# A change to a kernel

A Trainium2 kernel in raw Bass. Each change is traced through the code before it is run; then its result is given, and at the end why.

## The inputs

From the reference program:

~~~python
kernel_name = 'mk_prb_d1_jaxref_r4_63e233'
~~~

The reference program's inputs, by name, type and shape:

~~~text
L0_attn_hidden_states: float32 [8, 1024, 256]
L0_attn_Wq: float32 [256, 256]
L0_attn_Wk: float32 [256, 256]
L0_attn_Wv: float32 [256, 256]
L0_attn_Wo: float32 [256, 256]
L0_ffn_wqkv: float32 [2, 256, 1536]
L0_ffn_q_scale: float32 [2, 64]
L0_ffn_k_scale: float32 [2, 64]
L0_ffn_wo: float32 [2, 512, 256]
L0_ffn_ln_g: float32 [2, 256]
L0_ffn_ln_b: float32 [2, 256]
L0_ffn_w1: float32 [2, 256, 1364]
L0_ffn_b1: float32 [2, 1364]
L0_ffn_w2: float32 [2, 682, 256]
L0_ffn_b2: float32 [2, 256]
~~~

## The kernel

This version passes the check below. Parts that the changes do not touch are left out, as marked.

~~~python
from contextlib import ExitStack
import numpy as np
import concourse.bass as bass
from concourse import mybir
F32 = mybir.dt.float32
BF16 = mybir.dt.bfloat16
ALU = mybir.AluOpType
ACT = mybir.ActivationFunctionType
AX = mybir.AxisListType.X
P = 128
DIM = 256
KC = DIM // P
TILES = 8
SEQ = P * TILES
TH, TD = 16, 16
GROUPS, GH = 4, 4
VP = 32
VALUES = (slice(0, TD), slice(TD, VP))
# ... lines 19 to 24 stand in the diff
HID = 682
FB = 6
FLAST = HID - (FB - 1) * P
GATE_ROW = 64
HALF = P // 2
BAND = P + HALF
FULL = (FB - 1) * P
ENDS = GATE_ROW + FLAST
# ... lines 33 to 41 stand in the diff
            return ctx.enter_context(nc.sbuf_tensor(name, shape, dt))
        def sem(name):
            return ctx.enter_context(nc.semaphore("t_" + name))
        ps = ctx.enter_context(nc.psum_tensor("t_ps", [P, 8, 512], F32))
        RING = 3
        wqk_s = sb("wqk_s", [P, KC, 512])
        wv_s = sb("wv_s", [P, KC, TH * TD])
        wo_s = sb("two_s", [P, GROUPS // 2, DIM])
        causal_s = sb("causal_s", [P, 2 * P])
        earlier_s = sb("earlier_s", [TILES, TILES])
        eps_s = sb("eps_s", [P, 2])
# ... lines 53 to 58 stand in the diff
        xsum = sb("xsum", [P, KC, TILES])
        st = sb("t_st", [P, TILES, 6])
        mv = sb("t_mv", [P, TILES, 2])
# ... lines 62 to 68 stand in the diff
        weights = sb("weights", [P, RING * GH, 512])
        bsum = sb("bsum", [TILES, TH, VP])
        before = sb("before", [P, GROUPS, TILES])
        yT = sb("yT", [P, GROUPS, SEQ])
        den = sb("den", [P, SEQ])
        den_flat = sb("den_flat", [P, GH * SEQ // P])
# ... lines 75 to 80 stand in the diff
        var_ready = sem("var_ready")
        rstd_ready = sem("rstd_ready")
        xn_ready = sem("xn_ready")
# ... lines 84 to 89 left out
        high = sem("high")
        rest_ready = sem("rest_ready")
        mid = sem("mid")
# ... lines 93 to 98 stand in the diff
        before_ps = sem("before_ps")
        before_ready = sem("before_ready")
        score_ps = sem("score_ps")
        squared = sem("squared")
        diag = sem("diag")
        pv_done = sem("pv_done")
# ... lines 105 to 108 left out
        spread = sem("spread")
        y_group = sem("y_group")
        y_pair = sem("y_pair")
        den_ready = sem("den_ready")
        rden_ready = sem("rden_ready")
        y_tile = sem("y_tile")
        y_ready = sem("y_ready")
# ... lines 116 to 128 stand in the diff
            return 2 + 2 * (n % RING)
        def block_bank(m):
            return (4, 5, 2, 3)[m % 4]
        def by_parity(heads, odd):
            return heads.rearrange("p (a o h) d -> p a o h d", o=2, h=GH)[:, :, odd]
# ... lines 134 to 137 left out
        def _(sp):
            def load(b):
                sp.dma_start(xs[:, :, :], x[b].rearrange("(t p) d -> p t d", p=P)).then_inc(x_in, 16)
            def invert(b, g):
                i, row = b * (GROUPS - 1) + g, ONE[g % 2]
                sp.wait_ge(yT_ready, 2 * (b * GROUPS + g) + 2)
                sp.dma_start(den_flat[:, :], yT[row:P:VP, g, :]).then_inc(den_in, 16)
                sp.wait_ge(den_inverse, i + 1)
                if g >= 1:
                    sp.wait_ge(y_group, i)
                sp.dma_start(den[row:P:VP, :], den_flat[:, :]).then_inc(den_out, 16)
            def store_xn(b):
                sp.wait_ge(xn_ready, b * TILES + TILES)
                sp.dma_start(xn_d[b].rearrange("(t p) d -> p t d", p=P), xn[:, :, :]).then_inc(stored, 16)
            def store_xnT(b):
                sp.wait_ge(xnT_ready, b * TILES + TILES)
                sp.dma_start(xnT_d[b].rearrange("c p t -> p c t"), xnT[:, :, :]).then_inc(xnT_stored, 16)
            def store_attn(b):
                sp.wait_ge(ao_ready, b * TILES + TILES)
                sp.dma_start(attn_d[b].rearrange("(t p) d -> p t d", p=P), ao[:, :, :]).then_inc(stored if b + 1 < B else last_stored, 16)
            def store_parts(b, m):
                a, row, col = block_rows(m)
                if b >= 1 and m in (0, BLOCKS // 2):
                    for i in range(2):
                        sp.wait_ge(qkT_in[i], 16 * 2 * SLOTS * (2 * b))
                sp.wait_ge(low, b * BLOCKS + m + 1)
                sp.dma_start(parts_d[a, :, row:row + P, col:col + 512].rearrange("s r n -> r s n"), parts[:, m % PARTS, :, :])\
# ... lines 165 to 171 stand in the diff
                        sp.dma_start(qkT[g % 2][i * TD:(i + 1) * TD, a, :, :],
                                     parts_d[a, part, g * GH * TD:(g + 1) * GH * TD, :].rearrange("(h d) n -> d h n", d=TD))\
                            .then_inc(qkT_in[g % 2], 16)
            def heads(b):
                if b == 0:
                    sp.wait_ge(ones_set, 6 + 2 * TH)
# ... lines 178 to 190 left out
            for b in range(B):
# ... lines 192 to 202 left out
                if b < len(later):
                    sp.dma_start(*later[b]).then_inc(later_in, 16)
            sp.wait_ge(stored, 16 * (2 * B - 1))
            sp.wait_ge(xnT_stored, 16 * B)
        @block.gpsimd
        def _(pool):
# ... lines 209 to 214 stand in the diff
            pool.wait_ge(ones_set, 5)
            for h in range(TH):
                one = ONE[h // GH % 2]
                g.memset(vals[:, :, h, one:one + 1], 1.0).then_inc(ones_set, 1)
                g.memset(bsum[:, h, one:one + 1], float(P)).then_inc(ones_set, 1)
            g.memset(xnT[:, :, 0:1], 0.0).then_inc(ones_set, 1)
            def root(b):
                pool.wait_ge(var_ready, b + 1)
                g.tensor_tensor(rstd[:, :], ve[:, :], mhalf[:, :], ALU.pow).then_inc(rstd_ready, 1)
            def split(b):
# ... lines 225 to 243 stand in the diff
        def _(dve):
            v = nc.vector
# ... lines 246 to 256 left out
            def layer_norm(b, t):
# ... lines 258 to 261 left out
                v.tensor_scalar(xn[:, t, :], xs[:, t, :], mv[:, t, 0:1], rstd[:, t:t + 1],
                                ALU.subtract, ALU.mult).then_inc(xn_ready, 1)
            def invert_den(b, g):
                dve.wait_ge(den_in, 16 * (b * (GROUPS - 1) + g + 1))
                v.reciprocal(den_flat[:, :], den_flat[:, :]).then_inc(den_inverse, 1)
            def spread_den(b, g):
                dve.wait_ge(den_out, 16 * (b * (GROUPS - 1) + g + 1))
                v.stream_shuffle(den[:, :], den[:, :], [ONE[g % 2]] * 32).then_inc(spread, 1)
                dve.wait_ge(spread, 2 * (b * (GROUPS - 1) + g) + 1)
                v.tensor_scalar_mul(den[:, :], den[:, :], keep_s[:, g % 2:g % 2 + 1]).then_inc(spread, 1)
            def normalise(b, t):
                g, cols = GROUPS - 1, slice(t * P, (t + 1) * P)
                i, odd = b * TILES + t, g % 2
                if t == 0:
                    dve.wait_ge(yT_ready, 2 * (b * GROUPS + GROUPS))
                    dve.wait_ge(y_group, b * (GROUPS - 1) + g)
                else:
                    dve.wait_ge(y_tile, i)
                v.stream_shuffle(den[:, cols], yT[:, g, cols], [ONE[odd]] * 32).then_inc(den_ready, 1)
                dve.wait_ge(den_ready, i + 1)
                v.reciprocal(den[:, cols], den[:, cols]).then_inc(rden_ready, 1)
                dve.wait_ge(rden_ready, i + 1)
                v.scalar_tensor_tensor(yT[:, g, cols], yT[:, g, cols], keep_s[:, odd:odd + 1], den[:, cols], ALU.mult, ALU.mult)\
                    .then_inc(y_tile, 1)
                dve.wait_ge(y_tile, i + 1)
                v.tensor_tensor(yT[:, g, cols], yT[:, g - 1, cols], yT[:, g, cols], ALU.add).then_inc(y_ready, 1)
            def subtract_high(b, m):
                dve.wait_ge(high, b * BLOCKS + m + 1)
                if b >= 1 or m >= 2:
                    dve.wait_ge(low, b * BLOCKS + m - 1)
                v.tensor_tensor(rest[:, m % 2, :], ps[:, block_bank(m), :], parts[:, m % PARTS, 0, :], ALU.subtract).then_inc(rest_ready, 1)
            def project(b, last=None):
# ... lines 294 to 299 left out
                v.reduce_sum(xsum[:, :, :], xnT[:, :, 1:].rearrange("p c (t n) -> p c t n", n=P), AX).then_inc(xsum_ready, 1)
                if last is not None:
                    normalise(last, 3)
                for m in range(BLOCKS // 2, BLOCKS):
                    if last is not None:
                        normalise(last, m)
                    subtract_high(b, m)
            def attention(b, following):
                def add_before(g, half):
# ... lines 309 to 326 stand in the diff
                        add_before(g - 1, 1)
# ... lines 328 to 334 stand in the diff
                                tile_stats(following, t)
                        if g == 1:
                            variances(following)
                        if g % 2 and b >= len(later):
                            scale_tables((b - len(later)) * 2 + g // 2)
# ... lines 340 to 356 stand in the diff
                    dve.wait_ge(later_in, 16 * len(later))
                for t in range(2 * quarter, 2 * quarter + 2):
                    for l in range(LAYERS):
                        v.tensor_tensor(rot[:, t, l].rearrange("p a b d -> p (a b d)"), rot[:, t, l].rearrange("p a b d -> p (a b d)"),
                                        qks_s[:, l].rearrange("p a b d -> p (a b d)"), ALU.mult)
# ... lines 362 to 368 left out
            for b in range(B - 1):
                attention(b, b + 1)
                project(b + 1, b)
            attention(B - 1, None)
            for t in range(TILES):
                normalise(B - 1, t)
        @block.scalar
# ... lines 376 to 381 stand in the diff
                    act.wait_ge(xnT_stored, 16 * b)
                act.wait_ge(xnT_ps, b * TILES + t + 1)
                a.activation(xnT[:, :, 1 + t * P:1 + (t + 1) * P], ps[:, 2 + t % 2, 0:KC * P].rearrange("p (c n) -> p c n", c=KC),
# ... lines 385 to 390 stand in the diff
                last.then_inc(v_ready, 1)
            def copy_out(b, t):
                if t == 0 and b == B - 1:
                    act.wait_ge(stored, 16 * (2 * b + 1))
                elif t == 0:
                    act.wait_ge(stored, 16 * (2 * b + 2))
                act.wait_ge(ao_ps, b * TILES + t + 1)
# ... lines 398 to 403 stand in the diff
                    act.wait_ge(parts_out[0], 16 * (BLOCKS // 2) * (b + 1))
                act.wait_ge(qk_ps, b * BLOCKS + m + 1)
                a.activation(parts[:, m % PARTS, 0, :], ps[:, block_bank(m), :], ACT.Copy).then_inc(high, 1)
            def copy_mid(b, m):
                act.wait_ge(rest_ready, b * BLOCKS + m + 1)
                a.activation(parts[:, m % PARTS, 1, :], rest[:, m % 2, :], ACT.Copy).then_inc(mid, 1)
# ... lines 410 to 415 left out
            def copy_before(b):
                if b >= 1:
                    act.wait_ge(yT_ready, 2 * b * GROUPS)
# ... lines 419 to 424 left out
            def project(b, last=None):
# ... lines 426 to 446 left out
                copy_mid(b, BLOCKS - 1)
                if last is not None:
# ... lines 449 to 463 stand in the diff
                project(b + 1, b)
            attention(B - 1)
            for t in range(TILES):
                copy_out(B - 1, t)
        @block.tensor
        def _(pe):
            mm, tr = nc.tensor.matmul, nc.tensor.transpose
            pe.wait_ge(const_in, CONST_IN)
            def x_T(b, t):
# ... lines 473 to 475 left out
                for c in range(KC):
                    last = tr(ps[:, 2 + t % 2, c * P:(c + 1) * P], xn[:, t, c * P:(c + 1) * P], id_s[:, :])
                last.then_inc(xnT_ps, 1)
            def values(b, t):
                pe.wait_ge(xnT_ready, b * TILES + t + 1)
                if t >= 2:
# ... lines 482 to 487 stand in the diff
                f = a * TH * TD + row
                pe.wait_ge(xnT_ready, b * TILES + TILES)
                if m >= 4:
                    pe.wait_ge(rest_ready, b * BLOCKS + m - 3)
                for c in range(KC):
                    last = mm(ps[:, block_bank(m), :], wqk_s[:, c, f:f + P], xnT[:, c, 1 + col:1 + col + 512], start=(c == 0), stop=(c == KC - 1))
                last.then_inc(qk_ps, 1)
            def out_project(b, t):
                if t == 0:
                    pe.wait_ge(y_pair, b + 1)
# ... lines 498 to 515 left out
            def project(b, last_b=None):
# ... lines 517 to 530 left out
                    if last_b is not None:
                        out_project(last_b, m - 4)
                if last_b is not None:
# ... lines 534 to 585 stand in the diff
                project(b + 1, b)
# ... lines 587 to 597 stand in the diff
    with ExitStack() as ctx:
        def sb(name, shape, dt=F32):
            return ctx.enter_context(nc.sbuf_tensor(name, shape, dt))
        def sem(name):
            return ctx.enter_context(nc.semaphore("f_" + name))
# ... lines 603 to 606 left out
        ps = ctx.enter_context(nc.psum_tensor("f_ps", [P, 8, 512], F32))
# ... lines 608 to 694 left out
        score_ps = sem("score_ps")
# ... lines 696 to 724 left out
        MIDDLE, OWN, OLDEST, NEWEST = range(4)
        ROUNDS = PAIRS * TILES
        SLOTS = 4 * ROUNDS
# ... lines 728 to 760 left out
        def _(sp):
# ... lines 762 to 770 left out
            def load_residual(s, it):
                if s == 1 and it == ROUNDS - TILES:
                    sp.wait_ge(last_stored, 16)
# ... lines 774 to 780 left out
            def keep_k(step):
                n, s, l, it = step
                sp.wait_ge(score_ps, 4 * n + 4)
# ... lines 784 to 831 left out
            sp.dma_start(wo_s[:, :, :, :], wo).then_inc(wo_in, 16)
# ... lines 833 to 905 left out
        def _(dve):
# ... lines 907 to 914 left out
            def squares(step, a, sq_ready, normed, summed, done):
# ... lines 916 to 951 left out
            def normalise(step, q):
                n, s, l, it = step
                four = slice(4 * q, 4 * q + 4)
                dve.wait_ge(exped, 4 * n + 2 * q + 2)
                v.reciprocal(rsum[:, four], psum[:, four]).then_inc(rsum_ready, 1)
                dve.wait_ge(rsum_ready, 2 * n + q + 1)
                for h in range(4 * q, 4 * q + 4):
                    last = v.tensor_scalar_mul(chances(h), chances(h), rsum[:, h:h + 1])
                    if h % 2:
                        last.then_inc(prob, 1)
# ... lines 962 to 1048 left out
        def _(act):
# ... lines 1050 to 1082 left out
            def copy_qT(step):
                n, s, l, it = step
                act.wait_ge(qT_ps, n + 1)
                a.activation(qT[:, :, :], ps[:, QT, :].rearrange("p (c n) -> p c n", n=P), ACT.Copy).then_inc(qT_ready, 1)
# ... lines 1087 to 1093 left out
            def copy_pT(step):
                n, s, l, it = step
                for i in range(3):
                    act.wait_ge(pT_ps, 3 * n + i + 1)
                    a.activation(pT[:, 4 * i:4 * i + 4, :].rearrange("p a n -> p (a n)"), ps[:, i, :], ACT.Copy).then_inc(pT_ready, 1)
            def copy_oT(step):
                n, s, l, it = step
                act.wait_ge(oT_ps, n + 1)
                a.activation(oT[:, :, :].rearrange("p (z y) n -> p y z n", y=2),
                             ps[:, OT:OT + 2, 0:2 * P].rearrange("p y (z n) -> p y z n", n=P), ACT.Copy).then_inc(oT_ready, 1)
            def gelus(step):
# ... lines 1105 to 1107 left out
                for j in range(FB):
                    if j % 2 == 0:
                        act.wait_ge(up_ps, 3 * n + j // 2 + 1)
                    if j < FB - 1:
                        last = a.activation(act_u[:, j, :], ps[:, UP[j // 2], (j % 2) * 256 + P:(j % 2) * 256 + 2 * P], ACT.Gelu,
                                            bias=b1_s[:, l, 1, j:j + 1])
                    else:
                        last = a.activation(act_u[0:FLAST, j, :], ps[GATE_ROW:GATE_ROW + FLAST, UP[j // 2], 256:256 + P], ACT.Gelu,
                                            bias=b1_s[GATE_ROW:GATE_ROW + FLAST, l, 1, j:j + 1])
# ... lines 1117 to 1146 left out
        def _(pe):
            mm, tr = nc.tensor.matmul, nc.tensor.transpose
            def x_T(step):
# ... lines 1150 to 1154 left out
                tr(ps[:, XT, P:2 * P], xmid[s][:, it % 2, 0:P], id_s[:, :]).then_inc(xT_ps, 1)
# ... lines 1156 to 1173 left out
            def scores(step, att, ffn, p):
                n, s, l, it = step
                if p == 0 and n == 0:
                    pe.wait_ge(zeroed, ZEROED)
                if p == 0:
                    pe.wait_ge(kT_ready, n + 1)
                    pe.wait_ge(qT_ready, n + 1)
                if p == 0 and not att and some(n):
                    pe.wait_ge(pT_ready, 3 * n)
                if p == 2 and ffn:
                    pe.wait_ge(x2_ready, ffn[0] + 1)
                for k in range(2):
                    middle, corner = k * 256 + k * HALF, k * 256 + (1 - k) * P
                    for q in (p, p + 1):
                        h = PAIRS_OF_HEADS[q][k]
                        r = slice(h % 2 * HD, h % 2 * HD + HD)
                        for half in range(2):
                            rows = slice(half * HALF, half * HALF + HALF)
                            mm(ps[rows, SCORES[q], middle:middle + P], qT[r, h // 2, rows], kT[s][l][r, h // 2, HALF:HALF + P],
                               start=True, stop=True)
                    for q in (p, p + 1):
                        h = PAIRS_OF_HEADS[q][k]
                        r = slice(h % 2 * HD, h % 2 * HD + HD)
                        for half in range(2):
                            rows = slice(half * HALF, half * HALF + HALF)
                            last = mm(ps[rows, SCORES[q], corner:corner + HALF], qT[r, h // 2, rows],
                                      kT[s][l][r, h // 2, half * BAND:half * BAND + HALF], start=True, stop=True)
                        if k == 1:
                            last.then_inc(score_ps, 1)
# ... lines 1203 to 1214 left out
            def attend(step):
                n, s, l, it = step
                pe.wait_ge(v_ready, n + 1)
                pe.wait_ge(v_placed[s][l], 32 * it + 32)
                def place_of(h):
                    return slice(h % 2 * HD, h % 2 * HD + HD), OT + h // 2 % 2, h // 4 * P
                for h in range(HEADS):
                    if h in (0, 2):
                        pe.wait_ge(pT_ready, 3 * n + h // 2 + 1)
                    part, bank, c = place_of(h)
                    mm(ps[part, bank, c:c + P], vw[s][l][:, MIDDLE, h * HD:(h + 1) * HD], pT[:, h, :], start=(h < 4), stop=False,
                       skip_group_check=True)
                pe.wait_ge(pT_ready, 3 * n + 3)
                for four in range(2):
                    for half in range(2):
                        for k in range(4):
                            h = 4 * four + (0, 2, 1, 3)[k]
                            part, bank, c = place_of(h)
                            r = slice(h // 2 % 2 * HALF, h // 2 % 2 * HALF + HALF)
                            vals = OLDEST if half == 0 else NEWEST if h // 2 % 2 == 0 else OWN
                            last = mm(ps[part, bank, c + half * HALF:c + half * HALF + HALF], vw[s][l][r, vals, h * HD:(h + 1) * HD],
                                      pT[r, HEADS + 2 * four + h % 2, half * HALF:half * HALF + HALF], start=False, stop=(half == 1),
                                      skip_group_check=True)
                last.then_inc(oT_ps, 1)
# ... lines 1239 to 1313 left out
def transformer_constants():
    half = np.arange(0, HD, 2, dtype=np.float32)
# ... lines 1316 to 1333 left out
def program(nc, B, d, xn_d, attn_d, parts_d, xnT_d, out):
    with ExitStack() as ctx:
        wqkv_s = ctx.enter_context(nc.sbuf_tensor("wqkv_s", [P, LAYERS, KC, 3 * INNER], F32))
        id_s = ctx.enter_context(nc.sbuf_tensor("id_s", [P, P], F32))
        ao = ctx.enter_context(nc.sbuf_tensor("ao", [P, TILES, DIM], F32))
        rot = ctx.enter_context(nc.sbuf_tensor("rot", [P, TILES, LAYERS, 2, 2, HD], F32))
        qks_s = ctx.enter_context(nc.sbuf_tensor("qks_s", [P, LAYERS, 2, 2, HD], F32))
        masks_s = ctx.enter_context(nc.sbuf_tensor("masks_s", [P, 2, 2 * P + 1], F32))
        last_stored = ctx.enter_context(nc.semaphore("last_stored"))
# ... lines 1343 to 1349 stand in the diff
    return w.reshape(-1, P, w.shape[-1]).transpose(1, 0, 2)
def kernel(**inputs):
    import concourse.bacc as _bacc
    from concourse.bass_utils import run_bass_kernel_spmd as _run
    a = {k: np.asarray(v) for k, v in inputs.items()}
    x = a["L0_attn_hidden_states"]
    B = x.shape[0]
# ... lines 1357 to 1372 left out
    arrays = {
# ... lines 1374 to 1380 left out
        "b1": b1.reshape(LAYERS, 2, FB, P).transpose(3, 0, 1, 2),
        "w2": w2.reshape(LAYERS, FB, P, DIM).transpose(2, 0, 1, 3),
        "ln": ln.reshape(LAYERS, 2, KC, P).transpose(3, 0, 1, 2),
        "scales": scales,
        "ident": np.eye(P, dtype=np.float32),
# ... lines 1386 to 1391 stand in the diff
    nc = _bacc.Bacc("TRN2", target_bir_lowering=False, num_devices=1)
    d = {k[:-5]: nc.dram_tensor(k, v.shape, mybir.dt.from_np(v.dtype), kind="ExternalInput").ap() for k, v in arrays.items()}
    out = nc.dram_tensor("out_dram", x.shape, F32, kind="ExternalOutput").ap()
    xn_d = nc.dram_tensor("xn_dram", x.shape, F32).ap()
    attn_d = nc.dram_tensor("attn_dram", x.shape, F32).ap()
    parts_d = nc.dram_tensor("parts_dram", (2, 3, TH * TD, SEQ), BF16).ap()
    xnT_d = nc.dram_tensor("xnT_dram", (B, KC, P, 1 + SEQ), F32).ap()
    program(nc, B, d, xn_d, attn_d, parts_d, xnT_d, out)
    return _run(nc, [arrays], core_ids=[0]).results[0]["out_dram"]
~~~

## The check

Each version is built for the chip and then run in the instruction-level simulator with its race detector on. The run must end, and the outputs must be finite and agree with the reference within bounds. A version can fail by a data race, a semaphore race, a deadlock, NaN or inf, wrong values, a read of memory that it has not written, or a refusal by the build. The simulator fills memory that was never written with NaN and refuses most reads of bytes that still belong to an earlier tile. The race detector takes semaphore waits and drains, with what follows from them, as order. Queue order serves between TensorE's matmuls and transposes, except in the row-tile case below; on another engine it does not order a compute instruction's write after an earlier compute instruction's read, whatever the distance. It also counts as data races, when nothing orders them, two engines on one PSUM bank and 32-partition quadrant, reads included; two matmuls from different row tiles of one tiling mode into one bank and quadrant; and two Pool instructions in which different Q7 cores both read or both write the same 16 partitions, the cores being counted from each operand's start partition. A wait on an engine's compute instruction covers its earlier compute instructions. Most reads of SBUF or PSUM bytes last written under another tensor's name are refused, padding included.

## Change 1, to the kernel above

~~~diff
--- before.py
+++ after.py
@@ -19,6 +19,10 @@
 ONE = (TD, 0)
 SLOTS = 6
 SW = SLOTS * TD
+PAST = TILES // 2
+FORMS = P + VP
+PAIRS_IJ = [(i, j) for i in range(TD) for j in range(i + 1, TD)]
+ROW_PAIRS, ROW_SQUARES, ROW_LINEAR, ROW_ONE = 0, len(PAIRS_IJ), len(PAIRS_IJ) + TD, len(PAIRS_IJ) + 2 * TD
 TEPS = 32 * 1e-12
 LAYERS, HEADS, HD = 2, 8, 64
 INNER = HEADS * HD
@@ -33,9 +37,8 @@
 UPW = 2 * FULL + ENDS
 LN_EPS = 1e-5
 Q_SLOTS, K_SLOTS = (0, 0, 0, 1, 1, 2), (0, 1, 2, 0, 1, 0)
-STEPS = [[(0, 0, 0)], [(0, 1, 0)], [(1, 0, P), (3, 0, 0)], [(1, 1, 0)], [(2, 0, 2 * P), (6, 1, 0)], [(2, 1, 0)], [(3, 1, 0)], [(4, 1, 0)],
-         [(5, 1, P), (7, 1, 0)]]
-def taylor_block(nc, B, x, wqk, wv, wo, ident, causal, earlier, eps_rows, keep_rows, later, xn_d, attn_d, parts_d, xnT_d,
+STEPS = [[(0, 0, 0)], [(4, 1, 0)], [(1, 0, P), (3, 0, 0)], [(2, 0, 2 * P), (6, 1, 0)], [(5, 1, P), (7, 1, 0)]]
+def taylor_block(nc, B, x, wqk, wv, wo, ident, causal, earlier, eps_rows, keep_rows, forms, own_head, later, xn_d, attn_d, parts_d, xnT_d,
                  id_s, ao, rot, qks_s, last_stored):
     with ExitStack() as ctx:
         def sb(name, shape, dt=F32):
@@ -53,6 +56,11 @@
         keep_s = sb("keep_s", [P, 2])
         four_s = sb("four_s", [P, 1])
         mhalf = sb("mhalf", [P, TILES])
+        forms_s = sb("forms_s", [SW, FORMS], BF16)
+        own_s = sb("own_s", [P, P + 1])
+        zero_s = sb("zero_s", [P, 1])
+        krows = sb("krows", [P, GROUPS, PAST, GH, TD])
+        ksum = sb("ksum", [P, PAST * GH])
         xs = sb("xs", [P, TILES, DIM])
         xn = sb("xn", [P, TILES, DIM])
         xnT = sb("xnT", [P, KC, 1 + SEQ])
@@ -62,7 +70,15 @@
         ve = sb("t_ve", [P, TILES])
         rstd = sb("t_rstd", [P, TILES])
         PARTS = 6
-        parts = sb("parts", [P, PARTS, 3, 512], BF16)
+        shared = sb("shared", [P, PARTS, 3, 256])
+        parts = shared[:, :, :, :].bitcast(BF16)
+        space = shared[:, 2:6].rearrange("p a s n -> p (a s n)")
+        psi = space[:, 0:PAST * GH * FORMS].rearrange("p (th f) -> p th f", f=FORMS)
+        rest_w = space[:, PAST * GH * FORMS:PAST * GH * FORMS + 512]
+        small = shared[:, 0].rearrange("p s n -> p (s n)")
+        state_T = small[:, 0:FORMS]
+        state_main = small[:, FORMS:FORMS + P]
+        state_rest = small[:, FORMS + P:FORMS + 2 * P]
         rest = sb("rest", [P, 2, 512])
         vals = sb("vals", [P, TILES, TH, VP])
         qkT = [sb(f"qkT{i}", [SW, 2, GH, SEQ], BF16) for i in range(2)]
@@ -75,6 +91,7 @@
         const_in = sem("const_in")
         later_in = sem("later_in")
         ones_set = sem("ones_set")
+        forms_set = sem("forms_set")
         x_in = sem("x_in")
         stored = sem("stored")
         stats = sem("stats")
@@ -93,6 +110,14 @@
         low = sem("low")
         parts_out = [sem(f"parts_out{i}") for i in range(2)]
         qkT_in = [sem(f"qkT_in{i}") for i in range(2)]
+        krows_ready = sem("krows_ready")
+        pairs_ready = sem("pairs_ready")
+        ksum_ready = sem("ksum_ready")
+        psi_rest = sem("psi_rest")
+        state_ps = sem("state_ps")
+        state_kept = sem("state_kept")
+        turned_ps = sem("turned_ps")
+        state_ready = sem("state_ready")
         xsum_ready = sem("xsum_ready")
         bsum_ps = sem("bsum_ps")
         bsum_ready = sem("bsum_ready")
@@ -116,13 +141,21 @@
         ao_ps = sem("ao_ps")
         ao_ready = sem("ao_ready")
         consts = [(wqk_s[:, :, :], wqk), (wv_s[:, :, :], wv), (wo_s[:, :, :], wo), (id_s[:, :], ident),
-                  (causal_s[:, :], causal), (earlier_s[:, :], earlier), (eps_s[:, :], eps_rows), (keep_s[:, :], keep_rows)]
+                  (causal_s[:, :], causal), (earlier_s[:, :], earlier), (eps_s[:, :], eps_rows), (keep_s[:, :], keep_rows),
+                  (rest[0:SW, 0, 0:FORMS], forms), (own_s[:, :], own_head)]
         CONST_IN = 16 * len(consts)
         NS = len(STEPS)
+        AS = NS + 1
         BLOCKS = 8
-        DIAGONALS = {0: [(0, P)], 2: [(0, 2 * P)], 4: [(0, P), (2 * P, P)], 7: [(0, P)], 8: [(0, 2 * P)]}
-        DIAG_STEPS = list(DIAGONALS)
-        LAST_STEP = [max(i for i, step in enumerate(STEPS) if any(h == half for j, h, o in step)) for half in range(2)]
+        UNITS = [(kind, i, pair) for kind, i, pair in
+                 [("near", i, pair) for i in range(NS) for pair in range(2)] + [("state", NS, 0)] +
+                 [("past", NS, pair) for pair in range(2)] + [("rest", NS, 0)]]
+        NU = len(UNITS)
+        SQUARES = NU - 1
+        def squares_to(n):
+            return n // NU * SQUARES + sum(kind != "state" for kind, i, pair in UNITS[:n % NU])
+        DIAGONALS = {0: [(0, P)], 1: [(0, P)], 2: [(0, 2 * P)], 3: [(0, P), (2 * P, P)], 4: [(0, 2 * P)]}
+        LAST_STEP = [3, AS - 1]
         def first_column(j, half):
             return max(0, P * j - 512 * half)
         def unit_bank(n):
@@ -165,7 +198,7 @@
                     .then_inc(parts_out[m // (BLOCKS // 2)], 16)
             def load_heads(b, g):
                 if g >= 2 or b >= 1:
-                    sp.wait_ge(score_ps, (b * GROUPS + g - 1) * 2 * NS)
+                    sp.wait_ge(score_ps, (b * GROUPS + g - 1) * SQUARES)
                 sp.wait_ge(parts_out[g // 2], 16 * (BLOCKS // 2) * (b + 1))
                 for a, slots in enumerate((Q_SLOTS, K_SLOTS)):
                     for i, part in enumerate(slots):
@@ -209,6 +242,7 @@
             g = nc.gpsimd
             g.memset(mhalf[:, :], -0.5).then_inc(ones_set, 1)
             g.memset(four_s[:, :], 4.0).then_inc(ones_set, 1)
+            g.memset(zero_s[:, :], 0.0)
             g.memset(vals[:, :, :, :], 0.0).then_inc(ones_set, 1)
             g.memset(den[:, :], 1.0).then_inc(ones_set, 1)
             g.memset(bsum[:, :, :], 0.0).then_inc(ones_set, 1)
@@ -225,19 +259,41 @@
                 for m in range(BLOCKS):
                     pool.wait_ge(mid, b * BLOCKS + m + 1)
                     g.tensor_tensor(parts[:, m % PARTS, 2, :], rest[:, m % 2, :], parts[:, m % PARTS, 1, :], ALU.subtract).then_inc(low, 1)
-            def normalise(b):
-                for n in range(GROUPS - 1):
-                    pool.wait_ge(spread, 2 * (b * (GROUPS - 1) + n) + 2)
-                    g.tensor_tensor(yT[:, n, :], yT[:, n, :], den[:, :], ALU.mult).then_inc(y_group, 1)
-                    if n == 1:
-                        pool.wait_ge(y_group, b * (GROUPS - 1) + 2)
-                        g.tensor_tensor(yT[:, 1, :], yT[:, 0, :], yT[:, 1, :], ALU.add).then_inc(y_pair, 1)
-                    if n == 0 and b + 1 < B:
-                        root(b + 1)
+            def normalise(b, n):
+                pool.wait_ge(spread, 2 * (b * (GROUPS - 1) + n) + 2)
+                g.tensor_tensor(yT[:, n, :], yT[:, n, :], den[:, :], ALU.mult).then_inc(y_group, 1)
+                if n == 1:
+                    pool.wait_ge(y_group, b * (GROUPS - 1) + 2)
+                    g.tensor_tensor(yT[:, 1, :], yT[:, 0, :], yT[:, 1, :], ALU.add).then_inc(y_pair, 1)
+            def pairs(b, group):
+                if group == 0:
+                    pool.wait_ge(krows_ready, PAST * (b + 1))
+                    for half in parts_out:
+                        pool.wait_ge(half, 16 * (BLOCKS // 2) * (b + 1))
+                if b or group:
+                    pool.wait_ge(state_ps, b * GROUPS + group)
+                k = krows[:, group].rearrange("p t h d -> p (t h) d")
+                o = ROW_PAIRS
+                for i in range(TD - 1):
+                    width = TD - 1 - i
+                    last = g.tensor_tensor(psi[:, :, o:o + width], k[:, :, i:i + 1].to_broadcast([P, PAST * GH, width]),
+                                           k[:, :, i + 1:TD], ALU.mult)
+                    o += width
+                last.then_inc(pairs_ready, 1)
+            def attention(b):
+                pairs(b, 0)
+                pairs(b, 1)
+                if b + 1 < B:
+                    root(b + 1)
+                pairs(b, 2)
+                normalise(b, 0)
+                pairs(b, 3)
+                normalise(b, 1)
+                normalise(b, 2)
             root(0)
             split(0)
             for b in range(B):
-                normalise(b)
+                attention(b)
                 if b + 1 < B:
                     split(b + 1)
         @block.vector
@@ -309,18 +365,50 @@
                     tiles = slice(half * TILES // 2, (half + 1) * TILES // 2)
                     if g == 0 and half == 0:
                         dve.wait_ge(before_ready, b + 1)
-                    dve.wait_ge(pv_done, (b * GROUPS + g) * NS + LAST_STEP[half] + 1)
+                    dve.wait_ge(pv_done, (b * GROUPS + g) * AS + LAST_STEP[half] + 1)
                     v.tensor_tensor(yT[:, g, half * 512:(half + 1) * 512].rearrange("p (t n) -> p t n", n=P),
                                     ps[:, half, :].rearrange("p (t n) -> p t n", n=P),
                                     before[:, g, tiles].unsqueeze(2).to_broadcast([P, TILES // 2, P]), ALU.add).then_inc(yT_ready, 1)
                 def mask_diagonals(g, i):
-                    w = GH * (i % RING)
-                    dve.wait_ge(squared, ((b * GROUPS + g) * NS + i) * 2 + 2)
+                    w = GH * ((g * AS + i) % RING)
+                    dve.wait_ge(squared, (b * GROUPS + g) * SQUARES + 2 * i + 2)
                     for o, width in DIAGONALS[i]:
                         a = weights[:, w:w + GH, o:o + width]
                         last = v.scalar_tensor_tensor(a, a, 16.0, causal_s[:, 0:width].unsqueeze(1).to_broadcast([P, GH, width]),
                                                       ALU.add, ALU.mult)
                     last.then_inc(diag, 1)
+                def keep_state(g):
+                    group = b * GROUPS + g
+                    dve.wait_ge(state_ps, group + 1)
+                    v.tensor_copy(state_T, ps[:, unit_bank(g * NU + 2 * NS), 0:FORMS]).then_inc(state_kept, 1)
+                def turn_state(g):
+                    group, bank = b * GROUPS + g, unit_bank(g * NU + 2 * NS) + 1
+                    dve.wait_ge(turned_ps, group + 1)
+                    if group:
+                        dve.wait_ge(pv_done, group * AS)
+                    v.tensor_copy(state_main, ps[:, bank, 0:P])
+                    v.tensor_tensor(state_rest, ps[:, bank, P:2 * P], own_s[:, 0:P], ALU.mult).then_inc(state_ready, 1)
+                def other_rows(g):
+                    group = b * GROUPS + g
+                    if g == 0:
+                        dve.wait_ge(krows_ready, PAST * (b + 1))
+                        for half in parts_out:
+                            dve.wait_ge(half, 16 * (BLOCKS // 2) * (b + 1))
+                    if group:
+                        dve.wait_ge(state_ps, group)
+                    k = krows[:, g].rearrange("p t h d -> p (t h) d")
+                    squares = psi[:, :, ROW_SQUARES:ROW_SQUARES + TD]
+                    v.tensor_copy(psi[:, :, ROW_LINEAR:ROW_LINEAR + TD], k)
+                    v.reduce_sum(ksum[:, :], k, AX).then_inc(ksum_ready, 1)
+                    dve.wait_ge(ksum_ready, 4 * group + 1)
+                    v.tensor_scalar_add(ksum[:, :], ksum[:, :], 1.0).then_inc(ksum_ready, 1)
+                    dve.wait_ge(ksum_ready, 4 * group + 2)
+                    v.scalar_tensor_tensor(squares, k, 2.0, ksum[:, :].unsqueeze(2).to_broadcast([P, PAST * GH, TD]), ALU.mult, ALU.subtract)\
+                        .then_inc(ksum_ready, 1)
+                    v.tensor_scalar(psi[:, :, ROW_ONE:FORMS], ksum[:, :].unsqueeze(2).to_broadcast([P, PAST * GH, FORMS - ROW_ONE]),
+                                    -1.0 / (FORMS - ROW_ONE), 3.0 / (FORMS - ROW_ONE), ALU.mult, ALU.add).then_inc(ksum_ready, 1)
+                    dve.wait_ge(ksum_ready, 4 * group + 4)
+                    v.tensor_tensor(squares, squares, k, ALU.mult).then_inc(psi_rest, 1)
                 for g in range(GROUPS):
                     mask_diagonals(g, 0)
                     if g >= 1:
@@ -328,7 +416,9 @@
                     if following is not None and g == 0:
                         for t in range(4):
                             tile_stats(following, t)
-                    mask_diagonals(g, 2)
+                    mask_diagonals(g, 1)
+                    if g == 0:
+                        other_rows(0)
                     if following is not None:
                         if g == 0:
                             for t in range(4, TILES):
@@ -340,17 +430,21 @@
                         if g >= 2:
                             for t in range(2):
                                 layer_norm(following, (g - 2) * TILES // 2 + t)
-                    mask_diagonals(g, 4)
+                    mask_diagonals(g, 2)
                     if g >= 1:
                         invert_den(b, g - 1)
                     if following is not None and g >= 2:
                         for t in range(2, 4):
                             layer_norm(following, (g - 2) * TILES // 2 + t)
+                    mask_diagonals(g, 3)
+                    mask_diagonals(g, 4)
                     add_before(g, 0)
-                    mask_diagonals(g, 7)
-                    mask_diagonals(g, 8)
+                    keep_state(g)
                     if g >= 1:
                         spread_den(b, g - 1)
+                    turn_state(g)
+                    if g + 1 < GROUPS:
+                        other_rows(g + 1)
                 add_before(GROUPS - 1, 1)
             def scale_tables(quarter):
                 if quarter == 0:
@@ -376,6 +470,8 @@
         def _(act):
             a = nc.scalar
             act.wait_ge(const_in, CONST_IN)
+            a.activation(forms_s[:, :], rest[0:SW, 0, 0:FORMS], ACT.Copy).then_inc(forms_set, 1)
+            act.wait_ge(forms_set, 1)
             act.wait_ge(ones_set, 5 + 2 * TH)
             def copy_xT(b, t):
                 if t == 0 and b >= 1:
@@ -385,6 +481,9 @@
                              ACT.Copy).then_inc(xnT_ready, 1)
             def copy_v(b, t):
                 act.wait_ge(v_ps, b * TILES + t + 1)
+                if t < PAST:
+                    a.activation(krows[:, :, t, :, :], ps[:, 6 + t % 2, TH * TD:2 * TH * TD].rearrange("p (g h d) -> p g h d", h=GH, d=TD),
+                                 ACT.Copy).then_inc(krows_ready, 1)
                 for odd in range(2):
                     last = a.activation(by_parity(vals[:, t], odd)[:, :, :, VALUES[odd]],
                                         by_parity(ps[:, 6 + t % 2, 0:TH * TD].rearrange("p (h d) -> p h d", h=TH), odd), ACT.Copy)
@@ -398,6 +497,7 @@
                 a.activation(ao[:, t, :], ps[:, t % 2, 0:DIM], ACT.Copy).then_inc(ao_ready, 1)
             def copy_high(b, m):
                 if m == 0 and b >= 1:
+                    act.wait_ge(pv_done, b * GROUPS * AS)
                     for half in parts_out:
                         act.wait_ge(half, 16 * (BLOCKS // 2) * b)
                 if m == PARTS:
@@ -449,15 +549,25 @@
                     for t in range(3, TILES):
                         copy_out(last, t)
             def attention(b):
-                for s in range(GROUPS * NS):
-                    i = b * GROUPS * NS + s
-                    for pair in range(2):
-                        n = 2 * i + pair
-                        act.wait_ge(score_ps, n + 1)
-                        if i >= RING:
-                            act.wait_ge(pv_done, i - RING + 1)
-                        w, bank = GH * (s % RING) + 2 * pair, unit_bank(n)
-                        a.activation(weights[:, w:w + 2, :], ps[:, bank:bank + 2, :], ACT.Square, bias=four_s[:, :]).then_inc(squared, 1)
+                first = b * GROUPS * AS
+                for n in range(GROUPS * NU):
+                    kind, i, pair = UNITS[n % NU]
+                    s, bank = n // NU * AS + i, unit_bank(n)
+                    if kind == "state":
+                        continue
+                    act.wait_ge(score_ps, b * GROUPS * SQUARES + squares_to(n) + 1)
+                    if kind == "rest":
+                        if n // NU == 0:
+                            act.wait_ge(parts_out[1], 16 * (BLOCKS // 2) * (b + 1))
+                        if first + s >= AS:
+                            act.wait_ge(pv_done, first + s - AS + 1)
+                        a.activation(rest_w, ps[:, bank, :], ACT.Square, bias=own_s[:, P:P + 1]).then_inc(squared, 1)
+                    else:
+                        if pair == 0 and first + s >= RING:
+                            act.wait_ge(pv_done, first + s - RING + 1)
+                        w = GH * (s % RING) + 2 * pair
+                        a.activation(weights[:, w:w + 2, :], ps[:, bank:bank + 2, :], ACT.Square,
+                                     bias=four_s[:, :] if kind == "near" else zero_s[:, :]).then_inc(squared, 1)
             project(0)
             for b in range(B - 1):
                 attention(b)
@@ -482,6 +592,9 @@
                     pe.wait_ge(v_ready, b * TILES + t - 1)
                 for c in range(KC):
                     last = mm(ps[:, 6 + t % 2, 0:TH * TD], xnT[:, c, 1 + t * P:1 + (t + 1) * P], wv_s[:, c, :], start=(c == 0), stop=(c == KC - 1))
+                for c in range(KC if t < PAST else 0):
+                    last = mm(ps[:, 6 + t % 2, TH * TD:2 * TH * TD], xnT[:, c, 1 + t * P:1 + (t + 1) * P], wqk_s[:, c, TH * TD:2 * TH * TD],
+                              start=(c == 0), stop=(c == KC - 1))
                 last.then_inc(v_ps, 1)
             def heads(b, m):
                 a, row, col = block_rows(m)
@@ -534,52 +647,101 @@
                     for t in range(4, TILES):
                         out_project(last_b, t)
             def attention(b):
-                first = b * GROUPS * NS
+                def consumed(n):
+                    kind, i, pair = UNITS[n % NU]
+                    if kind == "state":
+                        pe.wait_ge(state_ready, b * GROUPS + n // NU + 1)
+                    else:
+                        pe.wait_ge(squared, b * GROUPS * SQUARES + squares_to(n) + 1)
+                def state(n):
+                    g = n // NU
+                    group, bank = b * GROUPS + g, unit_bank(n)
+                    pe.wait_ge(pairs_ready, group + 1)
+                    pe.wait_ge(psi_rest, group + 1)
+                    for j in range(PAST):
+                        for h in range(GH):
+                            last = mm(ps[h * VP:(h + 1) * VP, bank, 0:FORMS], vals[:, j, g * GH + h, :], psi[:, j * GH + h, :],
+                                      start=(j == 0), stop=(j == PAST - 1))
+                    last.then_inc(state_ps, 1)
+                def turn_state(g):
+                    bank = unit_bank(g * NU + 2 * NS) + 1
+                    pe.wait_ge(state_kept, b * GROUPS + g + 1)
+                    for r in range(0, P, VP):
+                        mm(ps[r:r + VP, bank, 0:P], state_T[:, r:r + VP], id_s[:, :], start=True, stop=True)
+                    for r in range(0, P, VP):
+                        last = mm(ps[r:r + VP, bank, P:2 * P], state_T[:, P:P + VP], id_s[:, :], start=True, stop=True)
+                    last.then_inc(turned_ps, 1)
                 def scores(n):
-                    s, pair = n // 2, n % 2
-                    g, step = s // NS, STEPS[s % NS]
+                    g, bank = n // NU, unit_bank(n)
+                    kind, i, pair = UNITS[n % NU]
                     if n >= RING:
-                        pe.wait_ge(squared, 2 * first + n - RING + 1)
+                        consumed(n - RING)
                     else:
                         pe.wait_ge(rest_ready, b * BLOCKS + BLOCKS)
                         pe.wait_ge(before_ready, b + 1)
-                    if s % NS == 0:
+                    if n % NU == 0:
                         pe.wait_ge(qkT_in[g % 2], 16 * 2 * SLOTS * (2 * b + g // 2 + 1))
+                    if b == 0 and n == 2 * NS + 1:
+                        pe.wait_ge(forms_set, 1)
+                    if kind == "state":
+                        state(n)
+                        return
+                    if kind == "rest":
+                        for h in range(GH):
+                            last = mm(ps[h * VP:(h + 1) * VP, bank, :], forms_s[:, P:P + VP], qkT[g % 2][:, 0, h, 512:2 * 512], start=True, stop=True)
+                        last.then_inc(score_ps, 1)
+                        return
                     for k in range(2):
                         h = 2 * pair + k
-                        for j, half, o in step:
+                        if kind == "past":
+                            for r in range(0, P, VP):
+                                last = mm(ps[r:r + VP, bank + k, :], forms_s[:, r:r + VP], qkT[g % 2][:, 0, h, 512:2 * 512], start=True, stop=True)
+                            continue
+                        for j, half, o in STEPS[i]:
                             c = first_column(j, half)
-                            last = mm(ps[:, unit_bank(n) + k, o:o + 512 - c], qkT[g % 2][:, 1, h, j * P:(j + 1) * P],
-                                      qkT[g % 2][:, 0, h, half * 512 + c:(half + 1) * 512], start=True, stop=True)
+                            for r in range(0, P, VP):
+                                last = mm(ps[r:r + VP, bank + k, o:o + 512 - c], qkT[g % 2][:, 1, h, j * P + r:j * P + r + VP],
+                                          qkT[g % 2][:, 0, h, half * 512 + c:(half + 1) * 512], start=True, stop=True)
                     last.then_inc(score_ps, 1)
-                def attend(s):
-                    g, i = s // NS, s % NS
-                    group = b * GROUPS + g
+                def attend(g, i):
+                    group, s = b * GROUPS + g, g * AS + i
                     if s == 0 and b >= 1:
                         pe.wait_ge(ao_ready, b * TILES)
                     if i < 2 and g >= 1:
                         pe.wait_ge(yT_ready, 2 * (group - 1) + i + 1)
-                    pe.wait_ge(squared, 2 * (first + s) + 2)
-                    if i in DIAGONALS:
-                        pe.wait_ge(diag, group * len(DIAG_STEPS) + DIAG_STEPS.index(i) + 1)
-                    for j, half, o in STEPS[i]:
-                        c = first_column(j, half)
+                    if i < NS:
+                        pe.wait_ge(squared, group * SQUARES + 2 * i + 2)
+                        pe.wait_ge(diag, group * len(DIAGONALS) + i + 1)
+                        for j, half, o in STEPS[i]:
+                            c = first_column(j, half)
+                            for h in range(GH):
+                                last = mm(ps[h * VP:(h + 1) * VP, half, c:512], vals[:, j, g * GH + h, :],
+                                          weights[:, GH * (s % RING) + h, o:o + 512 - c], start=(j in (0, PAST)),
+                                          stop=((j, half) == (2, 0)), skip_group_check=True)
+                    else:
+                        pe.wait_ge(squared, group * SQUARES + SQUARES)
+                        pe.wait_ge(state_ready, group + 1)
                         for h in range(GH):
-                            last = mm(ps[h * VP:(h + 1) * VP, half, c:512], vals[:, j, g * GH + h, :],
-                                      weights[:, GH * (i % RING) + h, o:o + 512 - c], start=(j == 0),
-                                      stop=((j, half) in ((2, 0), (7, 1))), skip_group_check=True)
+                            mm(ps[h * VP:(h + 1) * VP, 1, :], state_main[:, h * VP:(h + 1) * VP], weights[:, GH * (s % RING) + h, :],
+                               start=False, stop=False, skip_group_check=True)
+                        for h in range(GH):
+                            last = mm(ps[h * VP:(h + 1) * VP, 1, :], state_rest[:, h * VP:(h + 1) * VP], rest_w,
+                                      start=False, stop=True, skip_group_check=True)
                     last.then_inc(pv_done, 1)
-                units = 2 * GROUPS * NS
-                for n in range(RING):
-                    scores(n)
-                for s in range(GROUPS * NS):
-                    if 2 * s + RING < units:
-                        scores(2 * s + RING)
-                    if s >= 1:
-                        attend(s - 1)
-                    if 2 * s + RING + 1 < units:
-                        scores(2 * s + RING + 1)
-                attend(GROUPS * NS - 1)
+                units = GROUPS * NU
+                BEHIND = 4
+                last_of = {}
+                for n in range(units):
+                    kind, i, pair = UNITS[n % NU]
+                    last_of[n // NU, i] = n
+                ends = {n: step for step, n in last_of.items()}
+                for n in range(units + BEHIND):
+                    if n < units:
+                        scores(n)
+                    if n - BEHIND in ends:
+                        attend(*ends[n - BEHIND])
+                    if n % NU == 2 * NS + 1 and n < units:
+                        turn_state(n // NU)
             project(0)
             for b in range(B - 1):
                 attention(b)
@@ -587,11 +749,25 @@
             attention(B - 1)
             for t in range(TILES):
                 out_project(B - 1, t)
+def past_forms():
+    u = np.zeros((FORMS, TD), np.float32)
+    for f, (i, j) in enumerate(PAIRS_IJ):
+        u[f, i] = u[f, j] = 1.0
+    for i in range(TD):
+        u[ROW_SQUARES + i, i] = u[ROW_LINEAR + i, i] = 1.0
+    forms = np.zeros((SLOTS, TD, FORMS), np.float32)
+    for part in range(3):
+        forms[Q_SLOTS.index(part)] = u.T
+    k = np.arange(P)
+    own = np.zeros((P, P + 1), np.float32)
+    own[:, :P] = k[:, None] // VP == k[None, :] // VP
+    own[:, P] = np.where(P + k % VP >= ROW_LINEAR, 4.0, 0.0)
+    return forms.reshape(SW, FORMS), own
 def taylor_constants():
     k = np.arange(P)
     t = np.arange(TILES)
     causal = (k[:, None] <= k[None, :]).astype(np.float32)
-    earlier = 16.0 * (t[:, None] < t[None, :])
+    earlier = 16.0 * ((t[:, None] < t[None, :]) & (t[:, None] // PAST == t[None, :] // PAST))
     one = np.stack([k % VP == row for row in ONE], 1)
     return np.tile(causal, (1, 2)), earlier.astype(np.float32), np.where(one, TEPS, 0.0).astype(np.float32), np.where(one, 0.0, 1.0).astype(np.float32)
 def transformer_block(nc, PAIRS, x, xn_d, attn_d, xnT_d, wqkv_s, wo, w1, b1, w2, ln, id_s, rot, masks_s, last_stored, out):
@@ -1343,7 +1519,7 @@
         later = [(wqkv_s[:, :, :, :], d["wqkv"]), (rot[:, :, 0, :, :, :], d["rotary"]), (rot[:, :, 1, :, :, :], d["rotary"]),
                  (qks_s[:, :, :, :, :], d["scales"].partition_broadcast(P)), (masks_s[:, :, :], d["masks"])]
         taylor_block(nc, B, d["x"], d["t_wqk"], d["t_wv"], d["t_wo"], d["ident"], d["causal"], d["earlier"],
-                     d["eps_rows"], d["keep_rows"], later, xn_d, attn_d, parts_d, xnT_d, id_s, ao, rot, qks_s, last_stored)
+                     d["eps_rows"], d["keep_rows"], d["forms"], d["own_head"], later, xn_d, attn_d, parts_d, xnT_d, id_s, ao, rot, qks_s, last_stored)
         transformer_block(nc, B // 2, d["x"], xn_d, attn_d, xnT_d, wqkv_s, d["wo"], d["w1"], d["b1"], d["w2"], d["ln"], id_s, rot, masks_s,
                           last_stored, out)
 def chunked(w):
@@ -1386,6 +1562,8 @@
     }
     for name, c in zip(("causal", "earlier", "eps_rows", "keep_rows"), taylor_constants()):
         arrays[name] = c
+    for name, c in zip(("forms", "own_head"), past_forms()):
+        arrays[name] = c
     for name, c in zip(("rotary", "masks"), transformer_constants()):
         arrays[name] = c
     arrays = {f"{k}_dram": np.ascontiguousarray(v) for k, v in arrays.items()}
~~~

### Trace

1. The diff, in order.
- Constants PAST=4, FORMS=160, pair rows 0–119, squares 120–135, linear 136–151, ones 152–159; STEPS shrinks to five.
- New SBUF: forms_s, own_s, zero_s, krows, ksum. `parts` becomes a bitcast of `shared`; psi and rest_w alias slots 2–5, state_* slot 0.
- Nine semaphores; consts gain forms (through `rest`) and own_head.
- UNITS: 10 near, state, 2 past, rest, so NU=14, SQUARES=13, AS=6.
- SP: load_heads count. Pool: zero_s memset, pairs, new order. DVE: keep_state, turn_state, other_rows, mask order.
- ACT: forms copy, krows copy, pv_done wait, new attention. PE: K rows in values(), new attention.
- Host: past_forms, `earlier` limited to one half.

2. Does it fit? Taylor buffers before: wqk/wv/wo/causal 9216, small constants 84, xs+xn 16384, xnT 8200, statistics 384, parts 18432, rest 4096, vals 16384, qkT 32768, weights 24576, bsum 2048, before 128, yT 16384, den 4096, den_flat 128: 153308. program() adds 24576+512+8192+16384+2048+2056=53768. Sum 207076. New: 320+516+4+4096+64=5000, giving 212076. The Trainium skill's SBUF page gives about 208 KiB usable. Margin about 750 bytes; 32-byte rounding costs about 180. It fits, narrowly.

3. Alias sizes. Slots 2–5 hold 4·768=3072 fp32; psi 16·160=2560 plus rest_w 512 is 3072. state_* needs 160+256=416 of 768. All views name `shared`, so no foreign tensor's bytes are read.

4. Can psi or rest_w overwrite parts still being stored? pairs(b,0) and other_rows(0) wait both parts_out at 64(b+1), all eight stores. rest_w lies in slot 5 (m=5), and ACT waits parts_out[1]. state_T in slot 0 follows other_rows(0) on DVE. In the other direction, copy_high(b,0) waits `pv_done, b * GROUPS * AS`, which covers every PE read of psi, state and rest_w. Ordered both ways.

5. forms pass through `rest`. ACT reads them before any copy_high; subtract_high waits `high`, which covers that earlier ACT read. PE waits forms_set at n=11. zero_s has no increment, but later Pool memsets do, and ACT waits 5+2·TH. Closed.

6. krows. values() writes columns 256:512 of bank 6/7 for t<4; the second start=True clears bits, not data, and the first sum is finished. The krows copy precedes the v_ready increment on ACT, so bank reuse is covered. For batch b+1, PE reached v_ps only after waiting all pairs_ready and psi_rest of batch b, so Pool and DVE have finished reading krows.

7. other_rows on DVE: the skill's Vector page says the drain does not make a same-engine read-after-write safe. reduce_sum→1, wait 4g+1; add→2, wait 4g+2; squares→3, ones→4, wait 4g+4; then squares·k. Every RAW has its wait, and the next group's ksum write follows 4g+4. Pool writes columns 0–119, DVE 120–159: disjoint. Both wait state_ps for the preceding group before rewriting psi.

8. Algebra. Wanted: (q·k)²+8q·k+32. Pairs supply kᵢkⱼ(qᵢ+qⱼ)²; the qᵢ² coefficient must then be 2kᵢ²−kᵢS, less kᵢ for the linear forms: kᵢ(2kᵢ−(S+1)), which is the code. Linear forms (qᵢ+4)² leave 16S; eight ones rows of 16·(3−(S+1))/8 give 16(2−S), total 32. own[:,P] gives bias 4 from form 136 on and 0 for 128–135. Q_SLOTS.index selects slots 0, 3, 5, each q part once. `earlier` is dropped across halves, so nothing is counted twice.

9. Near coverage: half 0 has j=0,(1,3),2; half 1 has 4,6,(5,7). Step 2 fills 0:128 and 128:512; step 3 256+256; step 4 128+384. Each bank is full, so Square reads nothing unwritten. Diagonals sit at 0 or at o: step 3 at 0 and 256, steps 2 and 4 at 0 and 128. Matches. start at j=0 and j=4 are the first writers of banks 0 and 1; past accumulates with start=False.

10. PSUM units, g=0. state is n=10, bank 2+2(10%3)=4; turn uses bank 5. scores(10) waits consumed(7), same pair. n=13 waits consumed(10)=state_ready, raised after both DVE reads of bank 5. keep_state reads bank 4 while PE, gated by state_kept, writes bank 5 afterwards. n=16 waits squared count squares_to(13)+1=13. No same-bank overlap. All contractions start at partition 0, so there is one row tile.

11. Transpose shape. state is [h·32+v, form]; turn writes [form, h·32+v]. state_main slices of 32 columns contract 128 forms. The last 32 forms are repeated in four quadrants, masked by own_s, and rest_w quadrant h holds head h. Indices agree.

12. Could PE stall on turn_state(0) at n=11? keep_state follows add_before(0,0), needing pv_done 4, attend(0,3). ends maps 7→(0,3), issued at n=11 just before turn_state. mask 4 needs units 8 and 9, whose ACT write needs pv_done 2, issued at n=7. No cycle. Last trip: n=59 attends (3,5).

13. Weights ring: g·AS+i mod 3 agrees in ACT, DVE and attend. Unit 18 (s=8) waits pv_done 6, issued at n=17, before scores(21) needs it. rest_w of group 1 (s=11) waits 6, the previous group's last attend.

14. Pool order: pairs(2) waits two states; normalise 0 waits spread_den(0), at the tail of DVE group 1; pairs(3) then serves state(3). SP's invert(1) needs y_group 1, and spread_den(2) needs normalise 1, behind pairs(3), which waits three states. All lie earlier. root(b+1) needs variances in g=1, before any state(2). SP's order inside heads is left out, but neither order of load_heads and invert shown forms a cycle: load_heads waits (g−1)·13 scores, reached without it.

15. state_main for the next group: DVE waits `pv_done, group * AS`, all earlier attends. state_T rewriting follows state_ps, which covers PE's previous turn. attend i=1 now writes bank 1 first and waits yT_ready 2(group−1)+2, add_before(g−1,1). These counts agree.

16. Weighing: no certain fault found. The riskiest access is psi/rest_w over parts, closed by the parts_out waits and `act.wait_ge(pv_done, b * GROUPS * AS)`; the thin SBUF margin comes next, then an unseen SP order. The forecast is a pass.

Verdict before the run: it passes the check (chance of passing: 82 in 100).

### Result

The version passed the check. It also gave the right result on a Trainium2 chip.

## Why change 1 passed

A near version failed with a data race:

~~~text
PsumBankConflict: PSUM bank conflict (core 0): PE WRITE(t_ps) and the earlier Activation READ(t_ps) both use PSUM bank 7, partitions 0-31, and nothing orders them: the earlier instruction is Activation instruction #21 and engine PE is only synchronized with Activation instructions through #20.
Prior Instruction I-3813 : ACT Activation out=[dt.float32@krows_set+192:[[1024, 128], [256, 4], [1, 64]]] in=[dt.float32@t_ps_set+3840:[[4096, 128], [1, 256]], 0, 1, 0] func=ActivationFunctionType.Copy  update:S[t_krows_ready]++1
[cut]
~~~

From that version to this one:

~~~diff
--- before.py
+++ after.py
@@ -482,11 +482,11 @@
             def copy_v(b, t):
                 act.wait_ge(v_ps, b * TILES + t + 1)
+                if t < PAST:
+                    a.activation(krows[:, :, t, :, :], ps[:, 6 + t % 2, TH * TD:2 * TH * TD].rearrange("p (g h d) -> p g h d", h=GH, d=TD),
+                                 ACT.Copy).then_inc(krows_ready, 1)
                 for odd in range(2):
                     last = a.activation(by_parity(vals[:, t], odd)[:, :, :, VALUES[odd]],
                                         by_parity(ps[:, 6 + t % 2, 0:TH * TD].rearrange("p (h d) -> p h d", h=TH), odd), ACT.Copy)
                 last.then_inc(v_ready, 1)
-                if t < PAST:
-                    a.activation(krows[:, :, t, :, :], ps[:, 6 + t % 2, TH * TD:2 * TH * TD].rearrange("p (g h d) -> p g h d", h=GH, d=TD),
-                                 ACT.Copy).then_inc(krows_ready, 1)
             def copy_out(b, t):
                 if t == 0 and b == B - 1:
~~~

The easiest place to break is PSUM banks 6 and 7. `values` now puts K rows into columns `TH * TD:2 * TH * TD` of the bank that holds the V rows, so for t < 4 ACT must read the bank three times, once for K and twice for V, before PE refills it. The wait in `values` that guards this refill is `pe.wait_ge(v_ready, b * TILES + t - 1)`. In the passing version the `krows` copy stands before `last.then_inc(v_ready, 1)`, so a wait on `v_ready` covers it too.

The near version put that copy after the increment. Its message names ACT's read at `t_ps_set+3840`, which is 7·512+256: bank 7, the K columns. The output offset 192 is 3·64, so t=3. PE was synchronized through ACT instruction #20, and this read is #21. The conflicting write is likely `values` for t=5, whose wait is for `v_ready` 4, raised before the late copy. The message does not name the PE instruction.

The deciding rules are the check's, that a wait on an engine's compute instruction covers its earlier compute instructions, and the PSUM page's, that two engines may not use one bank and quadrant at once. The passing version ran correctly on the chip. The near version on the chip: not run.

The trace in hindsight. The forecast was right. Step 6 decided it: "The krows copy precedes the v_ready increment on ACT, so bank reuse is covered" is the property that the near version lacks. The closing step ranked psi over parts as riskiest instead; that place is guarded as step 4 says, but the near failure lay in step 6.

The recount gives 212076 bytes, about 750 below the limit of about 208 KiB, and about 180 for rounding; unit 10 in bank 4 with the turn in bank 5; `squares_to(13)+1` = 13; and n=59 for the last attend.

Step 14 rested on left-out SP lines. The pass settles that doubt and the SBUF margin for this build and this check.

To carry over. When a change adds a second read of a PSUM bank whose reuse is guarded by an existing semaphore that a compute instruction increments, and the read is on that instruction's engine, check that the new read is issued before that instruction or is covered by another wait, since the wait on that semaphore does not cover that engine's later instructions.
